# A change to a kernel

A Trainium2 kernel in Tile for eight cores. Each change is traced through the code before it is run; then its result is given, and at the end why.

## The inputs

From the reference program:

~~~python
kernel_name = 'mk_xattn_ffn_d1_seqx_r8_006601'
~~~

The reference program's inputs, by name, type and shape, before any split over the cores:

~~~text
x: bfloat16 [16, 128, 256]
ctx_1024: bfloat16 [16, 128, 128]
fside_BxSx2_0: bfloat16 [16, 128, 2]
L0_xattn_Wq: bfloat16 [256, 256]
L0_xattn_Wkv: bfloat16 [128, 512]
L0_xattn_Wout: bfloat16 [256, 256]
L0_xattn_bout: bfloat16 [256]
L0_ffn_gate_w: bfloat16 [32, 256]
L0_ffn_w_gate_up: bfloat16 [32, 256, 352]
L0_ffn_w_down: bfloat16 [32, 176, 256]
L0_ffn_ws_gate_up: bfloat16 [256, 704]
L0_ffn_ws_down: bfloat16 [352, 256]
~~~

## The kernel

This version passes the check below. Parts that the changes do not touch are left out, as marked.

~~~python
import numpy as np
import concourse.bass as bass
from concourse import mybir
F32 = mybir.dt.float32
BF = mybir.dt.bfloat16
I32 = mybir.dt.int32
AL = mybir.AluOpType
AF = mybir.ActivationFunctionType
AX = mybir.AxisListType
EN = mybir.EngineType
GROUPS = [list(range(8))]
P = 128
EPS = 1e-5
MAGIC = 12582912.0
SCALE = float(1 / np.sqrt(8.0))
BOUND = float(75.0 * np.sqrt(8.0))
def input_shard_spec():
    return {}
FLAG_AT = 0.5
def _bf16_bits(a):
    import ml_dtypes
    return np.asarray(a, dtype=np.float32).astype(ml_dtypes.bfloat16)
def _constants():
# ... lines 24 to 35 left out
    frq = np.tile([1.0, 0.01], (P, 1))
# ... lines 37 to 44 left out
def kernel(tc, ins, outs):
# ... lines 46 to 57 left out
    V, S, G, T = nc.vector, nc.scalar, nc.gpsimd, nc.tensor
# ... lines 59 to 64 left out
    ):
        def mm(shape=(P, 512), dt=F32):
            return pmm.tile(list(shape), dt, tag="mm", name="mmt")
        def st(shape=(P, 512), dt=F32):
            return pst.tile(list(shape), dt, tag="st", name="stt")
        def sb(shape, dt, name):
            return cp.tile(list(shape), dt, name=name)
        def slow_path():
# ... lines 73 to 105 left out
            def norm_rows(src, dst):
                V.bn_stats(s6[:], src)
                V.bn_aggr(mv[:], s6[:])
                V.tensor_scalar(ve[:], mv[:, 1:2], EPS, None, AL.add)
                G.tensor_tensor(rs[:], ve[:], epsn[:], AL.pow)
                V.tensor_scalar(dst, src, mv[:, 0:1], rs[:], AL.subtract, AL.mult)
            def transpose2(dst, src):
                p = mm((P, 2, P))
                for c in range(2):
                    T.transpose(p[:, c, :], src[:, c * P:(c + 1) * P], idf[:])
                V.tensor_copy(dst, p[:])
            with tc.For_i(0, 16, 1) as i:
# ... lines 118 to 152 left out
                po = pfin.tile([P, 512], F32, tag="fin", name="z_o")
# ... lines 154 to 251 left out
        with tc.manual_schedule(engines={EN.PE, EN.Activation, EN.DVE, EN.Pool, EN.SP}):
# ... lines 253 to 256 left out
            def own(dst, src, b):
                nc.sync.dma_start(out=dst[:, b, :], in_=src[:, b, bass.ds(pid, 1), :].rearrange("s e d -> s (e d)"))
# ... lines 259 to 275 left out
            br = sb((1, 256), BF, "br")
# ... lines 277 to 279 left out
            NL = cl.shape[1]
# ... lines 281 to 298 left out
            warm = sb((P, 512), BF, "warm")
# ... lines 300 to 306 left out
            vaug = sb((P, 2, 32, 9), BF, "vaug")
# ... lines 308 to 310 left out
            dm = sb((1, 1), F32, "dm")
            S.activation(dm[:], warm[0:1, 0:1], AF.Sin)
            ft = [pfin.tile([P, 512], F32, tag="fin", name="warmps"), True]
            def fill(n, w=128, to=None):
                t, flag = (to, True) if to is not None else ft
                for _ in range(n):
                    T.matmul(t[:, 512 - w:512], lhsT=warm[:, 0:128], rhs=warm[:, 0:w], start=flag, stop=flag)
            fill(8, 512)
            wqsw, wksw = sb((P, 2, 256), BF, "wqsw"), sb((P, 256), BF, "wksw")
            def pairswap(ap):
                return ap.rearrange("p (a two) -> p a two", two=2)[:, :, ::-1]
            def pairs(ap):
                return ap.rearrange("p (a two) -> p a two", two=2)
            m4f = sb((P, 4, P), BF, "m4f")
            G.tensor_copy(m4f[:], m4.unsqueeze(2).broadcast_to([P, 4, P]))
            G.tensor_copy(pairs(wqsw[:].rearrange("p c d -> p (c d)")), pairswap(wqt[:].rearrange("p c d -> p (c d)")))
            G.tensor_copy(pairs(wksw[:]), pairswap(wkvt[:, 0:256]))
            idf = sb((P, P), F32, "idf")
            G.tensor_copy(idf[:], idb)
            arg = sb((P, 2, 2, 2, 2), F32, "arg")
            argf = arg[:].rearrange("p c b a f -> p (c b a f)")
# ... lines 332 to 335 left out
            xT, ctT, mv1, rs1, ctab = [None] * 2, [None] * 2, [None] * 2, [None] * 2, [None] * 2
            pks, pqs, x2ps, x2s, rs2 = [None] * 2, [None] * 2, [None] * 2, [None] * 2, [None] * 2
            x2n = [sb((P, 256), BF, f"x2n{b}") for b in range(2)]
            wt_ = [sb((P, 32, P), BF, f"wt{b}") for b in range(2)]
            def stats1(src, name):
                s6 = sb((P, 6), F32, name + "s")
                V.bn_stats(s6[:], src)
                mv = sb((P, 2), F32, name + "m")
                V.bn_aggr(mv[:], s6[:])
                ve = sb((P, 1), F32, name + "v")
                V.tensor_scalar(ve[:], mv[:, 1:2], EPS, None, AL.add)
                rs = sb((P, 1), F32, name + "r")
                G.tensor_tensor(rs[:], ve[:], epsn[:], AL.pow)
                return mv, rs
            def transposed(src, n, name, pool):
                pt = pool((P, n, P), BF)
                for c in range(n):
                    T.transpose(pt[:, c, :], src[:, c * P:(c + 1) * P], idb)
                r = sb((P, n, P), BF, name)
                S.activation(r[:], pt[:], AF.Copy)
                return r
            def rowsT(w, n, name, pool):
                p1 = pool((n, P), BF)
                T.transpose(p1[:], w[:], idb)
                t1 = sb((n, P), BF, name)
                S.activation(t1[:], p1[:], AF.Copy)
                return t1
            def kproj(b, pk):
                for h in range(2):
                    for c, w in enumerate((wkvt, wksw)):
                        T.matmul(pk[:, (h * 2 + c) * P:(h * 2 + c + 1) * P], lhsT=w[:, h * P:(h + 1) * P], rhs=ctT[b][:, 0, :], start=True, stop=True)
                pks[b] = pk
            def vproj(b, pool):
                pv = pool((P, 256))
                T.matmul(pv[:], lhsT=ctT[b][:, 0, :], rhs=wkvt[:, 256:512], start=True, stop=True)
                S.activation(vaug[:, b, :, 0:8], pv[:].rearrange("p (h d) -> p h d", d=8), AF.Copy)
            def qproj_x(b, pool):
                pq = pool()
                for h in range(2):
                    for s, w in enumerate((wqt, wqsw)):
                        for c in range(2):
                            T.matmul(pq[:, (h * 2 + s) * P:(h * 2 + s + 1) * P], lhsT=w[:, c, h * P:(h + 1) * P], rhs=xT[b][:, c, :], start=(h + s + c) == 0, stop=False)
                pqs[b] = pq
            def qproj_m(b, t1):
                for h in range(2):
                    for s in range(2):
                        T.matmul(pqs[b][:, (h * 2 + s) * P:(h * 2 + s + 1) * P], lhsT=nch[32:34, s * 256 + h * P:s * 256 + (h + 1) * P], rhs=t1[32:34, :], start=False, stop=h + s == 2)
            def table(t1, b, pool, name):
                p2 = pool((P, 2, P))
                for c in range(2):
                    T.matmul(p2[:, c, :], lhsT=cxt[:, b, c, :], rhs=t1[0:32, :], start=True, stop=True)
                r = sb((P, 2, P), F32, name)
                S.activation(r[:], p2[:], AF.Copy)
                return r
            def qsplit(b):
                w = sb((P, 34), BF, f"qw{b}")
                V.tensor_copy(w[:, 32:33], mv1[b][:, 0:1])
                V.tensor_tensor(w[:, 33:34], mv1[b][:, 0:1], w[:, 32:33], AL.subtract)
                V.tensor_scalar(w[:, 0:16], cs[:], rs1[b][:], None, AL.mult)
                V.scalar_tensor_tensor(w[:, 16:32], cs[:], rs1[b][:], w[:, 0:16], AL.mult, AL.subtract)
                return w
            def rope_mul(ps, tab, h):
                tt = wp.tile([P, 2, P], F32, tag="ropet", name="ropet")
                V.tensor_tensor(tt[:], ps[:, h * 256:(h + 1) * 256].rearrange("p (c t) -> p c t", c=2), tab[:], AL.mult)
                return tt
            def rope_add(tt, h, dst, E=V):
                E.tensor_tensor(dst[:, h, :], tt[:, 0], tt[:, 1], AL.add)
            def low_part(E, tt, hi, lo, f32, h):
                E.tensor_tensor(f32[:, h, :], tt[:, 0], tt[:, 1], AL.add)
                E.tensor_tensor(lo[:, h, :], f32[:, h, :], hi[:, h, :], AL.subtract)
            def mask_heads(E, dst, src, h):
                E.tensor_tensor(dst[:, h], src[:, h, :].unsqueeze(1).broadcast_to([P, 4, P]), m4f[:], AL.mult)
            kx, qx = sb((P, 4), F32, "kx"), sb((P, 4), F32, "qx")
            def absmax(dst, b, src):
                V.tensor_reduce(dst[:, b * 2:b * 2 + 2], src[:], AX.X, AL.max, apply_absolute_value=True)
            def terms(b):
                return [(km[b], qs[b])] + ([(km[b], qls[b]), (kml[b], qs[b])] if b == 0 else [])
            def score(b, h, tile, i, n, j):
                kk, qq = terms(b)[n]
                T.matmul(tile[:, j * P:(j + 1) * P], lhsT=kk[32 * i:32 * i + 32, h, j, :], rhs=qq[32 * i:32 * i + 32, h, :], start=n == 0 and j == 0, stop=n == len(terms(b)) - 1 and j == 3, tile_position=(32 * i, 0))
            def scores_par(b, h):
                sts = [st() for _ in range(4)]
                for n in range(len(terms(b))):
                    for j in range(4):
                        for i in range(4):
                            score(b, h, sts[i], i, n, j)
                return sts
            def scores_pair(b, h, i0):
                sts = [st() for _ in range(2)]
                for n in range(len(terms(b))):
                    for j in range(4):
                        for i in range(2):
                            score(b, h, sts[i], i0 + i, n, j)
                return sts
            def exp1(b, h, i, tile):
                hh = h * 16 + i * 4
                S.activation(wt_[b][:, hh:hh + 4, :].rearrange("p h t -> p (h t)"), tile[:], AF.Exp, scale=SCALE)
            ops_, ats, recs, atTs = [None] * 2, [None] * 2, [None] * 2, [None] * 2
            def pv_mm(b, h, rng):
                for i in rng:
                    for j in range(4):
                        hd = h * 16 + i * 4 + j
                        T.matmul(ops_[b][:, hd, :], lhsT=wt_[b][:, hd, :], rhs=vaug[:, b, hd, :], start=True, stop=True)
            def norm(b, h):
                hs = slice(h * 16, h * 16 + 16)
                V.reciprocal(recs[b][:, hs], ops_[b][:, hs, 8])
                V.tensor_tensor(ats[b][:, hs, :], ops_[b][:, hs, 0:8], recs[b][:, hs].unsqueeze(2).broadcast_to([P, 16, 8]), AL.mult)
            def att_alloc(b):
                dt = F32 if b == 0 else BF
                ops_[b] = mm((P, 32, 9))
                ats[b], recs[b], atTs[b] = sb((P, 32, 8), dt, f"at{b}"), sb((P, 32), F32, f"rec{b}"), sb((P, 2, P), BF, f"atT{b}")
            def at_T(b, h, pool=None):
                pt = (pool or mm)((P, P), F32 if b == 0 else BF)
                T.transpose(pt[:], ats[b][:, h * 16:h * 16 + 16, :].rearrange("p h d -> p (h d)"), idf[:] if b == 0 else idb)
                return pt
            def x2_base(b, pa, first):
                T.matmul(pa, lhsT=idb, rhs=xt[:, b, :], start=first, stop=False)
                T.matmul(pa, lhsT=onesb[0:1, :], rhs=br[:], start=False, stop=False)
                x2ps[b] = pa
            def x2_att(b, h):
                T.matmul(x2ps[b], lhsT=atTs[b][:, h, :], rhs=woutt[:, h, :], start=False, stop=h == 1)
            sac = [sb((88, 4, P), BF, f"sac{b}") for b in range(2)]
            def shared_up(xTn, half, tile):
                for n, off in enumerate((0, 352)):
                    for f in range(2):
                        for c in range(2):
                            o = off + (half * 2 + f) * 88
                            T.matmul(tile[0:88, (n * 2 + f) * P:(n * 2 + f + 1) * P], lhsT=wsgut[:, c, o:o + 88], rhs=xTn[:, c, :], start=c == 0, stop=c == 1)
            def shared_tanh(b, half, tile):
                th = sb((88, 256), F32, f"sth{b}{half}")
                S.activation(th[:], tile[0:88, 0:256], AF.Tanh, scale=0.5)
                return th
            def shared_act(b, half, tile, th):
                V.scalar_tensor_tensor(th[:], th[:], 1.0, tile[0:88, 0:256], AL.add, AL.mult)
                V.scalar_tensor_tensor(sac[b][:, half * 2:half * 2 + 2, :].rearrange("p f t -> p (f t)"), th[:], 0.5, tile[0:88, 256:512], AL.mult, AL.mult)
            def shared_down(b, fin, first):
                for f in range(4):
                    T.matmul(fin, lhsT=sac[b][:, f, :], rhs=wsdnt[:, f, :], start=(f == 0 and first), stop=f == 3)
            V.tensor_tensor(arg[:, 1], pos[:].unsqueeze(3).broadcast_to([P, 2, 2, 2]), frq.unsqueeze(1).unsqueeze(1).broadcast_to([P, 2, 2, 2]), AL.mult)
            V.tensor_scalar(arg[:, 0], arg[:, 1], float(np.pi / 2), None, AL.add)
            V.tensor_scalar(rn[:], argf, float(1 / (2 * np.pi)), MAGIC, AL.mult, AL.add)
            V.tensor_scalar(rn[:], rn[:], MAGIC, float(2 * np.pi), AL.subtract, AL.mult)
            V.tensor_tensor(rn[:], argf, rn[:], AL.subtract)
            V.tensor_scalar(rn[:], rn[:], 3.1415925, -3.1415925, AL.min, AL.max)
            pc = st((34, 256))
            for c in range(2):
                T.matmul(pc[:], lhsT=onesb[:, 0:34], rhs=wqt[:, c, :], start=c == 0, stop=c == 1)
            S.activation(nch[32:34, 0:256], pc[32:34], AF.Copy, scale=-1.0)
            xT[0] = transposed(xt[:, 0, :], 2, "xT0", st)
            S.activation(cs[:], rn[:], AF.Sin)
            mv1[0], rs1[0] = stats1(xt[:, 0, :], "ln10")
            ktw = sb((P, 32), BF, "ktw")
            V.tensor_copy(ktw[:, 0:16], cs[:])
            V.tensor_tensor(ktw[:, 16:32], cs[:], ktw[:, 0:16], AL.subtract)
            ctT[0] = transposed(ct[:, 0, :], 1, "ctT0", st)
            pk0 = mm()
            qproj_x(0, mm)
            kt = rowsT(ktw, 32, "ktT", st)
            kproj(0, pk0)
            gtT, gtm = sb((P, 2, 32), BF, "gtT"), sb((P, 2, 32), BF, "gtm")
            pgt = st((P, 2, 32), BF)
            ktab0 = table(kt, 0, st, "ktab0")
            for c in range(2):
                T.transpose(pgt[:, c, :], gt[:, c * P:(c + 1) * P], idb[0:32, 0:32])
            S.activation(pairs(nch[32:34, 256:512]), pairswap(pc[32:34]), AF.Copy, scale=-1.0)
            qw0 = qsplit(0)
            fill(2, 256)
            kh0, k32, kl0 = sb((P, 2, P), BF, "kh0"), sb((P, 2, P), F32, "k32"), sb((P, 2, P), BF, "kl0")
            km[0], kml[0] = sb((P, 2, 4, P), BF, "km0"), sb((P, 2, 4, P), BF, "kml0")
            kmx[0] = kh0
            qt0 = rowsT(qw0, 34, "qtT0", st)
            S.activation(gtT[:], pgt[:], AF.Copy)
            S.activation(gtm[:], pgt[:], AF.Copy, scale=-1.0 / 256)
            qproj_m(0, qt0)
            tk0 = rope_mul(pks[0], ktab0, 0)
            tk1 = rope_mul(pks[0], ktab0, 1)
            rope_add(tk0, 0, kh0)
            low_part(G, tk0, kh0, kl0, k32, 0)
            mask_heads(G, kml[0], kl0, 0)
            qtab0 = table(qt0, 0, mm, "qtab0")
            ctT[1] = transposed(ct[:, 1, :], 1, "ctT1", st)
            ktab1 = table(kt, 1, st, "ktab1")
            xT[1] = transposed(xt[:, 1, :], 2, "xT1", st)
            S.activation(dm[:], warm[0:1, 0:1], AF.Exp)
            qh0, q32, ql0 = sb((P, 2, P), BF, "qh0"), sb((P, 2, P), F32, "q32"), sb((P, 2, P), BF, "ql0")
            qs[0], qls[0] = qh0, ql0
            mask_heads(V, km[0], kh0, 0)
            tq0 = rope_mul(pqs[0], qtab0, 0)
            rope_add(tk1, 1, kh0)
            rope_add(tq0, 0, qh0)
            low_part(V, tq0, qh0, ql0, q32, 0)
            vproj(0, mm)
            fill(2, 256)
            low_part(G, tk1, kh0, kl0, k32, 1)
            mask_heads(G, kml[0], kl0, 1)
            s0 = scores_par(0, 0)
            tq1 = rope_mul(pqs[0], qtab0, 1)
            mask_heads(V, km[0], kh0, 1)
            rope_add(tq1, 1, qh0)
            low_part(V, tq1, qh0, ql0, q32, 1)
            for i in range(4):
                exp1(0, 0, i, s0[i])
            pgc = mm((P, 2, 32))
            kproj(1, mm())
            for c in range(2):
                T.matmul(pgc[:, c, :], lhsT=idb, rhs=gtT[:, c, :], start=c == 0, stop=False)
                for d in range(2):
                    T.matmul(pgc[:, c, :], lhsT=onesb, rhs=gtm[:, d, :], start=False, stop=c + d == 2)
            pw = mm((P, 2, 2, P), BF)
            for a in range(2):
                for c in range(2):
                    T.transpose(pw[:, c, a, :], woutt[:, a, c * P:(c + 1) * P], idb)
            fill(1, 256)
            s1 = scores_pair(0, 1, 0)
            exp1(0, 1, 0, s1[0])
            exp1(0, 1, 1, s1[1])
            gcT, gch, gcl = sb((P, 2, 32), F32, "gcT"), sb((P, 2, 32), BF, "gch"), sb((P, 2, 32), BF, "gcl")
            V.tensor_copy(gcT[:], pgc[:])
            V.tensor_copy(gch[:], pgc[:])
            G.tensor_tensor(gcl[:], gcT[:], gch[:], AL.subtract)
            woT = sb((P, 2, 2, P), BF, "woT")
            V.tensor_copy(woT[:], pw[:])
            mv1[1], rs1[1] = stats1(xt[:, 1, :], "ln11")
            kh1, qh1 = sb((P, 2, P), BF, "kh1"), sb((P, 2, P), BF, "qh1")
            km[1] = sb((P, 2, 4, P), BF, "km1")
            kmx[1], qs[1] = kh1, qh1
            tk0 = rope_mul(pks[1], ktab1, 0)
            tk1 = rope_mul(pks[1], ktab1, 1)
            s1 += scores_pair(0, 1, 2)
            exp1(0, 1, 2, s1[2])
            exp1(0, 1, 3, s1[3])
            qw1 = qsplit(1)
            rope_add(tk0, 0, kh1, G)
            rope_add(tk1, 1, kh1, G)
            for h in range(2):
                mask_heads(G, km[1], kh1, h)
            G.tensor_copy(wi[:, :, :, 0:2], ix2.unsqueeze(2).broadcast_to([P, 8, 4, 2]))
            att_alloc(0)
            pv_mm(0, 0, range(4))
            norm(0, 0)
            wg2, bTb, bT = sb((P, 2, 32), F32, "wg2"), sb((P, 2, P), BF, "bTb"), sb((P, 2), BF, "bT")
            pw2 = st((P, 2, 32))
            for a in range(2):
                for i, g in enumerate((gch, gcl)):
                    for c in range(2):
                        T.matmul(pw2[:, a, :], lhsT=woT[:, c, a, :], rhs=g[:, c, :], start=(i + c + a) == 0, stop=(i + c + a) == 3)
            pbt = st((P, 2, 2), BF)
            for c in range(2):
                T.transpose(pbt[:, c, 0:1], br[:, c * P:(c + 1) * P], idb[0:1, 0:1])
            V.tensor_copy(wg2[:], pw2[:])
            V.tensor_copy(bT[:], pbt[:, :, 0])
            V.tensor_copy(bTb[:], bT[:].unsqueeze(2).broadcast_to([P, 2, P]))
            pv_mm(0, 1, range(1))
            fill(2, 256)
            pv_mm(0, 1, range(1, 2))
            fill(1, 256)
            fb = pfin.tile([P, 512], F32, tag="fin", name="lgx2")
            lg, pa0 = fb[:, 0:32], fb[:, 128:384]
            ft[0], ft[1] = fb, False
            sel = sb((P, 32), F32, "sel")
            V.tensor_copy(sel[:], zt)
            x2all = sb((P, 2, 8, P), BF, "x2all")
            iotm = sb((P, P, 8), BF, "iotm")
            mall, wall = sb((P, 8, 4), BF, "mall"), sb((P, 8, 4), BF, "wall")
            oall = [sb((P, 8, 256), BF, f"oall{b}") for b in range(2)]
            with tc.collective(replica_groups=GROUPS, shared_outs=[x2all[:], mall[:], wall[:], tka[:], yall[:], oall[0][:], oall[1][:]], sems=10) as cc:
                sx0, sx1, sm, sw, stk, sy0, sy1, so1, so0a, so0b = cc.sems
                atF = sb((P, 2, P), F32, "atF")
                pv_mm(0, 1, range(2, 4))
                norm(0, 1)
                pts = [at_T(0, 0, st)]
                for i, g in enumerate((gch, gcl)):
                    for j, w in enumerate((xT[0], bTb)):
                        for c in range(2):
                            T.matmul(lg, lhsT=w[:, c, :], rhs=g[:, c, :], start=(i + j + c) == 0, stop=False)
                x2_base(0, pa0, False)
                fill(1, 128)
                pts.append(at_T(0, 1, st))
                for h in range(2):
                    V.tensor_copy(atF[:, h, :], pts[h][:])
                    S.activation(atTs[0][:, h, :], pts[h][:], AF.Copy)
                T.matmul(lg, lhsT=atF[:, 0, :], rhs=wg2[:, 0, :], start=False, stop=False)
                x2_att(0, 0)
                qt1 = rowsT(qw1, 34, "qtT1", mm)
                fill(4, 128)
                pts.append(at_T(0, 1, st))
                V.tensor_copy(atF[:, 1, :], pts[1][:])
                S.activation(atTs[0][:, 1, :], pts[1][:], AF.Copy)
                fill(4, 128)
                T.matmul(lg, lhsT=atF[:, 1, :], rhs=wg2[:, 1, :], start=False, stop=False)
                x2_att(0, 1)
                qproj_x(1, mm)
                qproj_m(1, qt1)
                qtab1 = table(qt1, 1, mm, "qtab1")
                vproj(1, mm)
                ft[0], ft[1] = st(), True
                gmx, g8, t8 = sb((P, 8), F32, "gmx"), sb((P, 8), F32, "g8"), sb((P, 8), F32, "t8")
                k8, mk = sb((P, 8), I32, "k8"), sb((P, 32), BF, "mk")
                lgv = lg.rearrange("p (g e) -> p g e", e=4)
                V.tensor_reduce(gmx[:], lgv, AX.X, AL.max)
                s6 = sb((P, 6), F32, "ln20s")
                V.bn_stats(s6[:], pa0)
                V.max(g8[:], gmx[:])
                mv2, ve2, rs2[0] = sb((P, 2), F32, "ln20m"), sb((P, 1), F32, "ln20v"), sb((P, 1), F32, "ln20r")
                V.bn_aggr(mv2[:], s6[:])
                V.tensor_scalar(k8[:], gmx[:], g8[:, 2:3], None, AL.is_ge)
                V.tensor_scalar(ve2[:], mv2[:, 1:2], EPS, None, AL.add)
                V.copy_predicated(sel[:].rearrange("p (g e) -> p g e", e=4), k8[:].unsqueeze(2).broadcast_to([P, 8, 4]), lgv)
                G.tensor_tensor(rs2[0][:], ve2[:], epsn[:], AL.pow)
                tq0 = rope_mul(pqs[1], qtab1, 0)
                V.max(t8[:], sel[:])
                rope_add(tq0, 0, qh1)
                V.tensor_scalar(mk[:], sel[:], t8[:, 5:6], None, AL.is_ge)
                cc.remote_dma_broadcast_einops(mall[:], mk[:], remote_sem=sm, rearrange="R p (S f) -> S p R f")
                x2s[0] = sb((P, 256), F32, "x2_0")
                S.activation(x2s[0][:], pa0, AF.Copy)
                for c in range(2):
                    V.tensor_scalar(x2n[0][:, c * P:(c + 1) * P], pa0[:, c * P:(c + 1) * P], mv2[:, 0:1], rs2[0][:], AL.subtract, AL.mult)
                    cc.remote_dma_broadcast_einops(x2all[:, c], x2n[0][:, c * P:(c + 1) * P], remote_sem=(sx0, sx1)[c], repeat="R p f -> S p R f")
                nb, es, er = sb((P, 1), F32, "nb"), sb((P, 1), F32, "es"), sb((P, 1), F32, "er")
                ew, wg = sb((P, 32), F32, "ew"), sb((P, 32), BF, "wg")
                V.tensor_scalar(nb[:], t8[:, 0:1], rs2[0][:], -1.0, AL.mult, AL.mult)
                fill(9, 128)
                s2 = scores_par(1, 0)
                exp1(1, 0, 0, s2[0])
                cc.wait_inc(sm, 16, acquire=[mall[:]])
                tq1 = rope_mul(pqs[1], qtab1, 1)
                rope_add(tq1, 1, qh1)
                S.activation(ew[:], sel[:], AF.Exp, bias=nb[:], scale=rs2[0][:], accum_out=es[:])
                pp_ = mm()
                pp = pp_[:, 0:32].rearrange("p (b e) -> p b e", e=4)
                fill(3, 128, pp_)
                T.matmul(pp, lhsT=ust, rhs=mall[:], start=True, stop=False)
                T.matmul(pp, lhsT=nI, rhs=mall[:], start=False, stop=False)
                for b in range(7):
                    T.matmul(pp[:, b + 1:8, :], lhsT=onesb, rhs=mall[:, b, :].unsqueeze(1).broadcast_to([P, 7 - b, 4]), start=False, stop=b == 6)
                x2nT0 = transposed(x2n[0], 2, "x2nT0", mm)
                up0 = [pfin.tile([P, 512], F32, tag="fin", name="up0"), None]
                shared_up(x2nT0, 0, up0[0])
                psm = sb((P, 8, 4), BF, "psm")
                absmax(kx, 0, kh0)
                absmax(kx, 1, kh1)
                absmax(qx, 0, qh0)
                V.tensor_scalar(psm[:], pp, 1000.0, None, AL.add)
                D = sb((P, 8, 48, 4), BF, "D")
                for b in range(0, 8, 2):
                    V.tensor_tensor(D[:, b:b + 2], io48.unsqueeze(1).broadcast_to([P, 2, 48, 4]), psm[:, b:b + 2].unsqueeze(2).broadcast_to([P, 2, 48, 4]), AL.is_equal)
                    if b == 0:
                        V.reciprocal(er[:], es[:])
                        V.tensor_scalar(wg[:], ew[:], er[:], 8.0, AL.mult, AL.mult)
                        cc.remote_dma_broadcast_einops(wall[:], wg[:], remote_sem=sw, rearrange="R p (S f) -> S p R f")
                cc.wait_inc(sx0, 16, acquire=[x2all[:, 0]])
                cc.wait_inc(sx1, 16, acquire=[x2all[:, 1]])
                cc.wait_inc(sw, 16, acquire=[wall[:]])
                G.tensor_copy(iotm[:], iot.unsqueeze(2).broadcast_to([P, P, 8]))
                G.tensor_copy(wi[:, :, :, 2], wall[:])
                for i in range(1, 4):
# ... lines 693 to 698 left out
                def gather(c):
                    for b in range(8):
                        T.matmul(pgx[c][:, 0:192], lhsT=x2all[:, c, b, :], rhs=D[:, b].rearrange("p s e -> p (s e)"), start=b == 0, stop=b == 7)
                fill(4, 256, pgx[0])
                absmax(qx, 1, qh1)
                gather(0)
                gather(1)
                V.tensor_copy(xg[:, 0, :], pgx[0][:, 0:192])
                V.tensor_copy(xg[:, 1, :], pgx[1][:, 0:192])
                th0 = [None] * 2
                th0[0] = shared_tanh(0, 0, up0[0])
                shared_act(0, 0, up0[0], th0[0])
                s3 += scores_pair(1, 1, 2)
                exp1(1, 1, 2, s3[2])
# ... lines 713 to 718 left out
                xs = xg[:].rearrange("p c (s e) -> p c s e", e=4)
                ptk = mm()
                fill(3, 256, ptk)
                pes, sgs, pys = [], [], []
                for pr in range(2):
                    pe = st((88, 2, 4, 48))
                    for sd in range(2):
                        e = pr * 2 + sd
                        for f in range(4):
                            for c in range(2):
                                T.matmul(pe[:, sd, f, :], lhsT=wgut[:, e, c, f * 88:(f + 1) * 88], rhs=xs[:, c, :, e], start=c == 0, stop=c == 1)
                    pes.append(pe)
                    sg = sb((88, 2, 2, 48), F32, f"esg{pr}")
                    S.activation(sg[:], pe[:, :, 0:2, :], AF.Tanh, scale=0.5)
                    sgs.append(sg)
                for pr in range(2):
                    for sd in range(2):
                        for b in range(8):
                            T.matmul(ptk[64 * sd:64 * sd + 48, pr * 3:pr * 3 + 3], lhsT=D[:, b, :, pr * 2 + sd], rhs=wi[:, b, pr * 2 + sd, :], start=b == 0, stop=b == 7, tile_position=(0, 64 * sd))
                T.matmul(ptk[0:16, 8:12], lhsT=hind, rhs=kq[:], start=True, stop=True)
                def expert_act(pr):
                    V.scalar_tensor_tensor(sgs[pr][:], sgs[pr][:], 1.0, pes[pr][:, :, 0:2, :], AL.add, AL.mult)
                    V.tensor_tensor(ac[:, pr], sgs[pr][:], pes[pr][:, :, 2:4, :], AL.mult)
                def expert_down(pr):
                    py = st()
                    for sd in range(2):
                        for kc in range(2):
                            T.matmul(py[64 * sd:64 * sd + 48, 0:256], lhsT=ac[:, pr, sd, kc, :], rhs=wdnt[:, pr * 2 + sd, kc, :], start=kc == 0, stop=kc == 1, tile_position=(0, 64 * sd))
                    pys.append(py)
                def expert_out(pr):
                    V.tensor_scalar(yt[0:48, pr, :], pys[pr][0:48, 0:256], wsl[0:48, pr:pr + 1], None, AL.mult)
                    S.activation(yt[64:112, pr, :], pys[pr][64:112, 0:256], AF.Copy, scale=wsl[64:112, pr:pr + 1])
                    for o0 in (0, 64):
                        cc.remote_dma_broadcast_einops(yall[o0:o0 + 48, pr], yt[o0:o0 + 48, pr], remote_sem=(sy0, sy1)[pr], repeat="R p f -> S p R f")
                att_alloc(1)
                pv_mm(1, 0, range(4))
                up0[1] = mm()
                expert_act(0)
                expert_down(0)
                pv_mm(1, 1, range(4))
                ptk3 = ptk[:, 0:6].rearrange("p (q k) -> p q k", k=3)
                V.tensor_reduce(kqm[:], ptk[0:16, 8:12], AX.X, AL.max)
                for o0 in (0, 64):
                    V.tensor_copy(wsl[o0:o0 + 48, :], ptk3[o0:o0 + 48, :, 2])
                V.tensor_scalar(tks[0:16, 2:3], kqm[:], BOUND, None, AL.is_le)
                expert_act(1)
                expert_down(1)
                shared_up(x2nT0, 1, up0[1])
                for o0 in (0, 64):
                    V.tensor_reduce(tks[o0:o0 + 48, 0:2], ptk3[o0:o0 + 48, :, 0:2], AX.X, AL.add)
                for o0 in (0, 64):
                    cc.remote_dma_broadcast_einops(tka[o0:o0 + 48], tks[o0:o0 + 48], remote_sem=stk, repeat="R p f -> S p R f")
                expert_out(0)
                expert_out(1)
                for h in range(2):
                    norm(1, h)
                    pt = at_T(1, h)
                    S.activation(atTs[1][:, h, :], pt[:], AF.Copy)
                th0[1] = shared_tanh(0, 1, up0[1])
                cc.wait_inc(stk, 32, acquire=[tka[:]])
                rel = sb((P, 2, 8), BF, "rel")
                DT = sb((P, 2, P, 8), BF, "DT")
                def dt(pr):
                    for g in range(2):
                        V.tensor_tensor(DT[:, pr, g * 64:g * 64 + 64, :], iotm[:, g * 64:g * 64 + 64, :], rel[:, pr, :].unsqueeze(1).broadcast_to([P, 64, 8]), AL.is_equal)
                V.tensor_scalar(rel[:], tka[:, :, 0:2].rearrange("p r a -> p a r"), rcol[:], None, AL.subtract)
                dt(0)
                dt(1)
                shared_act(0, 1, up0[1], th0[1])
                pa1 = mm((P, 256))
                x2_base(1, pa1[:], True)
                x2_att(1, 0)
                x2_att(1, 1)
                mv3, rs2[1] = stats1(pa1[:], "ln21")
                V.tensor_scalar(x2n[1][:], pa1[:], mv3[:, 0:1], rs2[1][:], AL.subtract, AL.mult)
                x2s[1] = sb((P, 256), F32, "x2_1")
                S.activation(x2s[1][:], pa1[:], AF.Copy)
                fin0 = pfin.tile([P, 512], F32, tag="fin", name="fin0")
                cc.wait_inc(sy0, 32, acquire=[yall[:, 0]])
                cc.wait_inc(sy1, 32, acquire=[yall[:, 1]])
                for pr in range(2):
                    for r in range(8):
                        T.matmul(fin0[:, 0:256], lhsT=DT[:, pr, :, r], rhs=yall[:, pr, r, :], start=(pr + r == 0), stop=False)
                shared_down(0, fin0[:, 0:256], False)
                of0 = sb((P, 256), BF, "of0")
                V.tensor_tensor(of0[:], fin0[:, 0:256], x2s[0][:], AL.add)
                for p0, sem in ((0, so0a), (64, so0b)):
                    cc.remote_dma_broadcast_einops(oall[0][p0:p0 + 64], of0[p0:p0 + 64], remote_sem=sem, repeat="R p f -> S p R f")
                x2nT1 = transposed(x2n[1], 2, "x2nT1", mm)
                up1 = [st(), st()]
                shared_up(x2nT1, 0, up1[0])
                shared_up(x2nT1, 1, up1[1])
                th1 = [shared_tanh(1, half, up1[half]) for half in range(2)]
                for half in range(2):
                    shared_act(1, half, up1[half], th1[half])
                fin1 = mm((P, 256))
                shared_down(1, fin1[:], True)
                fl = sb((P, 8, 3), BF, "fl")
                V.tensor_scalar(fl[:, :, 0:2], tka[:, :, 0:2], 0.0, flm[:, 0:1], AL.is_equal, AL.mult)
                V.tensor_scalar(fl[:, :, 2], tka[:, :, 2], 1.0, flm[:, 1:2], AL.is_lt, AL.mult)
                pfl = mm((1, 24))
                T.matmul(pfl[:], lhsT=onesb[:, 0:1], rhs=fl[:], start=True, stop=True)
                flf, fli = sb((1, 1), F32, "flf"), sb((1, 1), I32, "fli")
                V.tensor_reduce(flf[:], pfl[:], AX.X, AL.max)
                V.tensor_scalar(fli[:], flf[:], FLAG_AT, None, AL.is_ge)
                of1 = sb((P, 256), BF, "of1")
                V.tensor_tensor(of1[:], fin1[:], x2s[1][:], AL.add)
                cc.remote_dma_broadcast_einops(oall[1][:], of1[:], remote_sem=so1, repeat="R p f -> S p R f")
                cc.wait_inc(so0a, 16, acquire=[oall[0][0:64]])
                cc.wait_inc(so0b, 16, acquire=[oall[0][64:128]])
                cc.wait_inc(so1, 16, acquire=[oall[1][:]])
            ov = out.rearrange("(two e) s d -> s two e d", two=2)
            for p0 in (0, 64):
                nc.sync.dma_start(out=ov[p0:p0 + 64, 0], in_=oall[0][p0:p0 + 64])
            nc.sync.dma_start(out=ov[:, 1], in_=oall[1][:])
        flag = nc.values_load(fli[0:1, 0:1], min_val=0, max_val=1)
        with tc.If(flag > 0):
            slow_path()
~~~

## The check

Each version is built for the chip and then run in the instruction-level simulator with its race detector on. The run must end, and the outputs must be finite and agree with the reference within bounds. A version can fail by a data race, a semaphore race, a deadlock, NaN or inf, wrong values, a read of memory that it has not written, or a refusal by the build. The simulator fills memory that was never written with NaN and refuses most reads of bytes that still belong to an earlier tile. Tile gives a tile its slot at its first write; tiles of one tag take their slots in the order in which the code first writes them, while other ready work may be reordered; a deadlock over slots is found when the kernel is built. The race detector takes semaphore waits and drains, with what follows from them, as order. Queue order serves between TensorE's matmuls and transposes, except in the row-tile case below; on another engine it does not order a compute instruction's write after an earlier compute instruction's read, whatever the distance. It also counts as data races, when nothing orders them, two engines on one PSUM bank and 32-partition quadrant, reads included; two matmuls from different row tiles of one tiling mode into one bank and quadrant; and two Pool instructions in which different Q7 cores both read or both write the same 16 partitions, the cores being counted from each operand's start partition. A wait on an engine's compute instruction covers its earlier compute instructions. Most reads of SBUF or PSUM bytes last written under another tensor's name are refused, padding included.

## Change 1, to the kernel above

~~~diff
--- before.py
+++ after.py
@@ -435,14 +435,14 @@
                 for i in rng:
                     for j in range(4):
                         hd = h * 16 + i * 4 + j
-                        T.matmul(ops_[b][:, hd, :], lhsT=wt_[b][:, hd, :], rhs=vaug[:, b, hd, :], start=True, stop=True)
+                        T.matmul(ops_[b][h][:, hd % 16, :], lhsT=wt_[b][:, hd, :], rhs=vaug[:, b, hd, :], start=True, stop=True)
             def norm(b, h):
                 hs = slice(h * 16, h * 16 + 16)
-                V.reciprocal(recs[b][:, hs], ops_[b][:, hs, 8])
-                V.tensor_tensor(ats[b][:, hs, :], ops_[b][:, hs, 0:8], recs[b][:, hs].unsqueeze(2).broadcast_to([P, 16, 8]), AL.mult)
-            def att_alloc(b):
+                V.reciprocal(recs[b][:, hs], ops_[b][h][:, :, 8])
+                V.tensor_tensor(ats[b][:, hs, :], ops_[b][h][:, :, 0:8], recs[b][:, hs].unsqueeze(2).broadcast_to([P, 16, 8]), AL.mult)
+            def att_alloc(b, p1):
                 dt = F32 if b == 0 else BF
-                ops_[b] = mm((P, 32, 9))
+                ops_[b] = [mm((P, 16, 9)), p1((P, 16, 9))]
                 ats[b], recs[b], atTs[b] = sb((P, 32, 8), dt, f"at{b}"), sb((P, 32), F32, f"rec{b}"), sb((P, 2, P), BF, f"atT{b}")
             def at_T(b, h, pool=None):
                 pt = (pool or mm)((P, P), F32 if b == 0 else BF)
@@ -468,6 +468,12 @@
             def shared_act(b, half, tile, th):
                 V.scalar_tensor_tensor(th[:], th[:], 1.0, tile[0:88, 0:256], AL.add, AL.mult)
                 V.scalar_tensor_tensor(sac[b][:, half * 2:half * 2 + 2, :].rearrange("p f t -> p (f t)"), th[:], 0.5, tile[0:88, 256:512], AL.mult, AL.mult)
+            def shared_silu(b, half, tile):
+                sg = sb((88, 256), F32, f"ssg{b}{half}")
+                S.activation(sg[:], tile[0:88, 0:256], AF.Silu)
+                return sg
+            def shared_mul(b, half, tile, sg):
+                V.tensor_tensor(sac[b][:, half * 2:half * 2 + 2, :].rearrange("p f t -> p (f t)"), sg[:], tile[0:88, 256:512], AL.mult)
             def shared_down(b, fin, first):
                 for f in range(4):
                     T.matmul(fin, lhsT=sac[b][:, f, :], rhs=wsdnt[:, f, :], start=(f == 0 and first), stop=f == 3)
@@ -545,8 +551,12 @@
             for a in range(2):
                 for c in range(2):
                     T.transpose(pw[:, c, a, :], woutt[:, a, c * P:(c + 1) * P], idb)
+            pbt = mm((P, 2, 2), BF)
+            for c in range(2):
+                T.transpose(pbt[:, c, 0:1], br[:, c * P:(c + 1) * P], idb[0:1, 0:1])
             fill(1, 256)
             s1 = scores_pair(0, 1, 0)
+            fill(2, 256)
             exp1(0, 1, 0, s1[0])
             exp1(0, 1, 1, s1[1])
             gcT, gch, gcl = sb((P, 2, 32), F32, "gcT"), sb((P, 2, 32), BF, "gch"), sb((P, 2, 32), BF, "gcl")
@@ -555,6 +565,9 @@
             G.tensor_tensor(gcl[:], gcT[:], gch[:], AL.subtract)
             woT = sb((P, 2, 2, P), BF, "woT")
             V.tensor_copy(woT[:], pw[:])
+            bTb, bT = sb((P, 2, P), BF, "bTb"), sb((P, 2), BF, "bT")
+            V.tensor_copy(bT[:], pbt[:, :, 0])
+            V.tensor_copy(bTb[:], bT[:].unsqueeze(2).broadcast_to([P, 2, P]))
             mv1[1], rs1[1] = stats1(xt[:, 1, :], "ln11")
             kh1, qh1 = sb((P, 2, P), BF, "kh1"), sb((P, 2, P), BF, "qh1")
             km[1] = sb((P, 2, 4, P), BF, "km1")
@@ -570,21 +583,16 @@
             for h in range(2):
                 mask_heads(G, km[1], kh1, h)
             G.tensor_copy(wi[:, :, :, 0:2], ix2.unsqueeze(2).broadcast_to([P, 8, 4, 2]))
-            att_alloc(0)
+            att_alloc(0, st)
             pv_mm(0, 0, range(4))
             norm(0, 0)
-            wg2, bTb, bT = sb((P, 2, 32), F32, "wg2"), sb((P, 2, P), BF, "bTb"), sb((P, 2), BF, "bT")
+            wg2 = sb((P, 2, 32), F32, "wg2")
             pw2 = st((P, 2, 32))
             for a in range(2):
                 for i, g in enumerate((gch, gcl)):
                     for c in range(2):
                         T.matmul(pw2[:, a, :], lhsT=woT[:, c, a, :], rhs=g[:, c, :], start=(i + c + a) == 0, stop=(i + c + a) == 3)
-            pbt = st((P, 2, 2), BF)
-            for c in range(2):
-                T.transpose(pbt[:, c, 0:1], br[:, c * P:(c + 1) * P], idb[0:1, 0:1])
             V.tensor_copy(wg2[:], pw2[:])
-            V.tensor_copy(bT[:], pbt[:, :, 0])
-            V.tensor_copy(bTb[:], bT[:].unsqueeze(2).broadcast_to([P, 2, P]))
             pv_mm(0, 1, range(1))
             fill(2, 256)
             pv_mm(0, 1, range(1, 2))
@@ -609,7 +617,7 @@
                         for c in range(2):
                             T.matmul(lg, lhsT=w[:, c, :], rhs=g[:, c, :], start=(i + j + c) == 0, stop=False)
                 x2_base(0, pa0, False)
-                fill(1, 128)
+                fill(6, 128)
                 pts.append(at_T(0, 1, st))
                 for h in range(2):
                     V.tensor_copy(atF[:, h, :], pts[h][:])
@@ -627,7 +635,6 @@
                 qproj_x(1, mm)
                 qproj_m(1, qt1)
                 qtab1 = table(qt1, 1, mm, "qtab1")
-                vproj(1, mm)
                 ft[0], ft[1] = st(), True
                 gmx, g8, t8 = sb((P, 8), F32, "gmx"), sb((P, 8), F32, "g8"), sb((P, 8), F32, "t8")
                 k8, mk = sb((P, 8), I32, "k8"), sb((P, 32), BF, "mk")
@@ -642,11 +649,11 @@
                 V.tensor_scalar(ve2[:], mv2[:, 1:2], EPS, None, AL.add)
                 V.copy_predicated(sel[:].rearrange("p (g e) -> p g e", e=4), k8[:].unsqueeze(2).broadcast_to([P, 8, 4]), lgv)
                 G.tensor_tensor(rs2[0][:], ve2[:], epsn[:], AL.pow)
-                tq0 = rope_mul(pqs[1], qtab1, 0)
                 V.max(t8[:], sel[:])
-                rope_add(tq0, 0, qh1)
                 V.tensor_scalar(mk[:], sel[:], t8[:, 5:6], None, AL.is_ge)
                 cc.remote_dma_broadcast_einops(mall[:], mk[:], remote_sem=sm, rearrange="R p (S f) -> S p R f")
+                tq0 = rope_mul(pqs[1], qtab1, 0)
+                rope_add(tq0, 0, qh1)
                 x2s[0] = sb((P, 256), F32, "x2_0")
                 S.activation(x2s[0][:], pa0, AF.Copy)
                 for c in range(2):
@@ -655,7 +662,7 @@
                 nb, es, er = sb((P, 1), F32, "nb"), sb((P, 1), F32, "es"), sb((P, 1), F32, "er")
                 ew, wg = sb((P, 32), F32, "ew"), sb((P, 32), BF, "wg")
                 V.tensor_scalar(nb[:], t8[:, 0:1], rs2[0][:], -1.0, AL.mult, AL.mult)
-                fill(9, 128)
+                fill(16, 128)
                 s2 = scores_par(1, 0)
                 exp1(1, 0, 0, s2[0])
                 cc.wait_inc(sm, 16, acquire=[mall[:]])
@@ -669,6 +676,7 @@
                 T.matmul(pp, lhsT=nI, rhs=mall[:], start=False, stop=False)
                 for b in range(7):
                     T.matmul(pp[:, b + 1:8, :], lhsT=onesb, rhs=mall[:, b, :].unsqueeze(1).broadcast_to([P, 7 - b, 4]), start=False, stop=b == 6)
+                vproj(1, mm)
                 x2nT0 = transposed(x2n[0], 2, "x2nT0", mm)
                 up0 = [pfin.tile([P, 512], F32, tag="fin", name="up0"), None]
                 shared_up(x2nT0, 0, up0[0])
@@ -735,6 +743,7 @@
                     for sd in range(2):
                         for b in range(8):
                             T.matmul(ptk[64 * sd:64 * sd + 48, pr * 3:pr * 3 + 3], lhsT=D[:, b, :, pr * 2 + sd], rhs=wi[:, b, pr * 2 + sd, :], start=b == 0, stop=b == 7, tile_position=(0, 64 * sd))
+                S.activation(dm[:], warm[0:1, 0:1], AF.Silu)
                 T.matmul(ptk[0:16, 8:12], lhsT=hind, rhs=kq[:], start=True, stop=True)
                 def expert_act(pr):
                     V.scalar_tensor_tensor(sgs[pr][:], sgs[pr][:], 1.0, pes[pr][:, :, 0:2, :], AL.add, AL.mult)
@@ -750,9 +759,8 @@
                     S.activation(yt[64:112, pr, :], pys[pr][64:112, 0:256], AF.Copy, scale=wsl[64:112, pr:pr + 1])
                     for o0 in (0, 64):
                         cc.remote_dma_broadcast_einops(yall[o0:o0 + 48, pr], yt[o0:o0 + 48, pr], remote_sem=(sy0, sy1)[pr], repeat="R p f -> S p R f")
-                att_alloc(1)
+                att_alloc(1, mm)
                 pv_mm(1, 0, range(4))
-                up0[1] = mm()
                 expert_act(0)
                 expert_down(0)
                 pv_mm(1, 1, range(4))
@@ -763,7 +771,9 @@
                 V.tensor_scalar(tks[0:16, 2:3], kqm[:], BOUND, None, AL.is_le)
                 expert_act(1)
                 expert_down(1)
+                up0[1] = st()
                 shared_up(x2nT0, 1, up0[1])
+                fill(4, 256, ptk)
                 for o0 in (0, 64):
                     V.tensor_reduce(tks[o0:o0 + 48, 0:2], ptk3[o0:o0 + 48, :, 0:2], AX.X, AL.add)
                 for o0 in (0, 64):
@@ -774,17 +784,17 @@
                     norm(1, h)
                     pt = at_T(1, h)
                     S.activation(atTs[1][:, h, :], pt[:], AF.Copy)
-                th0[1] = shared_tanh(0, 1, up0[1])
+                th0[1] = shared_silu(0, 1, up0[1])
                 cc.wait_inc(stk, 32, acquire=[tka[:]])
                 rel = sb((P, 2, 8), BF, "rel")
                 DT = sb((P, 2, P, 8), BF, "DT")
-                def dt(pr):
+                def dt(pr, E):
                     for g in range(2):
-                        V.tensor_tensor(DT[:, pr, g * 64:g * 64 + 64, :], iotm[:, g * 64:g * 64 + 64, :], rel[:, pr, :].unsqueeze(1).broadcast_to([P, 64, 8]), AL.is_equal)
+                        E.tensor_tensor(DT[:, pr, g * 64:g * 64 + 64, :], iotm[:, g * 64:g * 64 + 64, :], rel[:, pr, :].unsqueeze(1).broadcast_to([P, 64, 8]), AL.is_equal)
                 V.tensor_scalar(rel[:], tka[:, :, 0:2].rearrange("p r a -> p a r"), rcol[:], None, AL.subtract)
-                dt(0)
-                dt(1)
-                shared_act(0, 1, up0[1], th0[1])
+                dt(0, V)
+                dt(1, V)
+                shared_mul(0, 1, up0[1], th0[1])
                 pa1 = mm((P, 256))
                 x2_base(1, pa1[:], True)
                 x2_att(1, 0)
@@ -808,9 +818,9 @@
                 up1 = [st(), st()]
                 shared_up(x2nT1, 0, up1[0])
                 shared_up(x2nT1, 1, up1[1])
-                th1 = [shared_tanh(1, half, up1[half]) for half in range(2)]
+                th1 = [shared_silu(1, half, up1[half]) for half in range(2)]
                 for half in range(2):
-                    shared_act(1, half, up1[half], th1[half])
+                    shared_mul(1, half, up1[half], th1[half])
                 fin1 = mm((P, 256))
                 shared_down(1, fin1[:], True)
                 fl = sb((P, 8, 3), BF, "fl")
@@ -831,6 +841,6 @@
             for p0 in (0, 64):
                 nc.sync.dma_start(out=ov[p0:p0 + 64, 0], in_=oall[0][p0:p0 + 64])
             nc.sync.dma_start(out=ov[:, 1], in_=oall[1][:])
-        flag = nc.values_load(fli[0:1, 0:1], min_val=0, max_val=1)
+            flag = nc.values_load(fli[0:1, 0:1], min_val=0, max_val=1)
         with tc.If(flag > 0):
             slow_path()
~~~

### Trace

1. Hunks in order.
- `pv_mm`, `norm`, `att_alloc`: the `(P, 32, 9)` tile becomes two `(P, 16, 9)` tiles, the second from `p1`.
- New `shared_silu` and `shared_mul`, SBUF tiles `ssg{b}{half}`.
- `pbt` moves to tag `mm`, after `pw`; `fill(2, 256)` is added; `bT`, `bTb` are copied earlier.
- `att_alloc(0, st)`; the old `pbt` is removed.
- `fill(1, 128)` becomes `fill(6, 128)`, and 9 becomes 16.
- `vproj(1, mm)` moves after the `pp` matmuls.
- `rope_mul`/`rope_add` of `tq0` move after the `mk` broadcast.
- A dummy Silu on `dm` is added.
- `att_alloc(1, mm)`; `up0[1]` moves from `mm` to `st`; `fill(4, 256, ptk)` is added.
- Half 1 of b=0 and both halves of b=1 use Silu.
- `dt(pr, E)` is called with V.
- `values_load` moves inside `manual_schedule`.

2. Slot counts. The pool sizes are in omitted lines. `scores_par` interleaves writes to four `st` tiles, so `st` has at least 4 banks. `fin` needs at least 1. The old code holds `ptk`, `ops_[1]` and `up0[1]` together, so `mm` needs 3. PSUM has 8 banks, so 4 + 3 + 1 is forced.

3. Split indices. For h=0, i=0, j=0, hd=0 and the slice is `ops_[b][0][:, 0, :]`. For h=0, i=3, j=3, hd=15 gives slice 15 of tile 0. For h=1, i=0, hd=16 and `hd % 16` = 0 in tile 1; the last is hd=31, slice 15. `norm` reads all 16 slices and column 8 of the same tile, while `recs` and `ats` keep `hs`. Each matmul writes 9 columns with `start=True`, which clears bits but leaves neighbouring data. 144 fp32 fit one bank.

4. `pbt = mm((P, 2, 2), BF)`. Is there a slot? At its first write the `mm` tiles in use are `pgc` (copied later), `pks[1]` (read by `rope_mul` later) and `pw` (copied to `woT` later). That is three, so `pbt` is the fourth on three slots. PE must wait for one release. The first to come is `pgc`, after `V.tensor_copy(gcT[:], pgc[:])` and `V.tensor_copy(gch[:], pgc[:])`. Does DVE reach those without PE work beyond `pbt`? DVE has ahead of them `rope_mul(pqs[0], qtab0, 1)`, `mask_heads(V, km[0], kh0, 1)`, `rope_add` and `low_part(V, tq1, ...)`. These read `pqs[0]`, `qtab0`, `kh0`, all made from PE results issued before `pbt`. `pgc` needs `gtT` and `gtm`, copied earlier by ScalarE. PE stalls, DVE copies, the slot frees and PE goes on. There is no cycle, although this is a wait on readers coded later.

5. `pbt` contents. Each transpose writes `pbt[:, c, 0:1]`, one bf16. The Trainium skill's page "PSUM — Partial Sum Buffer" says a last slot without a partner is paired with zero; that lands in `pbt[:, c, 1]`, which nobody reads. The read `pbt[:, :, 0]` covers written elements. `br` reaches the transposes through a tracked tensor. `bT` and `bTb` are written before the `lg` matmuls read `bTb`.

6. `att_alloc(0, st)`. `ops_[0][0]` takes an `mm` slot after `pgc`, `pks[1]`, `pw` and `pbt` have had all their readers coded. `ops_[0][1]` is first written at `pv_mm(0, 1, range(1))`, after `pw2`. The `s1` tiles are freed by their Exp readers. Next on `st` come `at_T(0, 0, st)`, `at_T(0, 1, st)` and the unread third one: with `ops_[0][1]` that is four at most, and the second transpose already needs `norm(0, 1)`, which is the last reader of `ops_[0][1]`. Then `ft[0]` has only `fill(16, 128)` as its user before `scores_par(1, 0)` claims four slots. Enough.

7. Fills into `fb`. `ft[1]` is False, width 128, columns 384:512. `lg` is 0:32 and `pa0` is 128:384, so extra fills touch neither. The first `lg` matmul with `start` true cleared the bank, so the first fill overwrites and later ones add finite values that nothing reads. No start flag intervenes to drop partial sums of `lg` or `pa0`.

8. `vproj(1, mm)` after `pp`. The `mm` order is now `qt1`, `pq`, `qtab1`'s tile, `pp_`, `pv`, `x2nT0`. At `pv` the tile of `qtab1` has been copied by ScalarE and `pqs[1]` has its last reader, `tq1`, already coded. `x2nT0` then finds `pp_` live, `pv` live only until its ScalarE copy, and a free slot. ScalarE reaches that copy after `exp1(1, 0, 0, ...)` and the `ew` Exp, neither needing later PE work. `vaug[:, 1]` is written well before `pv_mm(1, 0, ...)`.

9. Moving `tq0`. It reads `pqs[1]` and `qtab1`, both ready, and `rope_add` writes `qh1[:, 0]` before `scores_par(1, 0)`. `V.max(t8[:], sel[:])` and `mk` do not use it. The order of broadcasts on `sm`, `sx0`, `sx1` stays, and no semaphore count changes.

10. `att_alloc(1, mm)`. Live `mm` tiles are `ptk`, `ops_[1][0]`, `ops_[1][1]`: three, since `up0[1]` left. `at_T(1, 0)` needs `norm(1, 0)` first, which frees `ops_[1][0]`; `ptk` is free after the `tks` reduce. Closed.

11. `up0[1] = st()`. Earlier `st` tiles: `pes[0]`, `pes[1]`, `pys[0]`, `pys[1]`. Both `pes` tiles have their last readers in `expert_act(0)` and `expert_act(1)`, coded before. So `up0[1]` takes one of those slots. `up1` later needs two more; `pys` are freed by `expert_out`, and `up0[1]` by `shared_mul`.

12. `fill(4, 256, ptk)` with `start=True` over columns 256:512. Do the reads of `ptk3` that follow survive? Bits are cleared, not data, and no group in `ptk` is still open: the `hind` matmul was the last. Columns 0:6 and 8:12 stay. Could PE collide with DVE in that bank? Both accesses are in one tile, and same-tile pairs on one bank are serialised: `kqm` and `wsl` reads, then fills, then `tks` reduces. None of these DVE reads waits for work behind the fills.

13. Silu arithmetic. Old: (tanh(g/2)+1)·g·0.5·u, which is g·sigmoid(g)·u. New: Silu(g)·u. Same value. Half 0 of b=0 still pairs `shared_tanh` with `shared_act`. `shared_mul` has one PSUM input, `tile[0:88, 256:512]`, and one SBUF input, so the one-PSUM-input rule holds; the bf16 output is in SBUF. "ScalarE: Activation LUTs" in the Trainium skill lists Silu, so the function is legal. `warm` and `dm` are old tensors; the dummy only overwrites `dm`. `sac[b]` is still fully written, halves 0:2 and 2:4.

14. `flag = nc.values_load(fli[0:1, 0:1], ...)` inside the manual block. `fli` is written by DVE in `V.tensor_scalar(fli[:], flf[:], FLAG_AT, ...)` earlier in code, and the load is a tracked reader at the end of every engine's stream. No engine's earlier work depends on it. `tc.If(flag > 0)` follows as before. The Trainium skill does not say how a register load behaves in this block; the printed lines show no broken dependency.

15. Weighing. Shapes, writers, start flags and semaphore counts close. The riskiest new access is the first write of `pbt` on a full `mm` tag; it closes on the `gcT` and `gch` copies of `pgc`, which need nothing from PE after `pbt`. Residual risk is a slot cycle in the build there, then the register load's new place. The forecast is a pass.

Verdict before the run: it passes the check (chance of passing: 77 in 100).

### Result

The version passed the check.

## Why change 1 passed

A near version deadlocked:

~~~text
concourse.bass_interp.DeadlockException: Deadlock detected!
Tile mmt_915 (needed by I-950, InstMatmult from kernel.py::463) is waiting for a slot of tag 'mm' of pool 'pmm' (bufs=3); all of that tag's slots are held by mmt_818, mmt_894, mmt_895.
If the tiles on a line above must be live at the same time, raise bufs= for their tag or give some of them another tag.
Core 0, ins I-951, InstMatmult from kernel.py::463 deadlocked waiting for instruction I-950, InstMatmult from kernel.py::463 to start in instruction I-951
Core 0, ins I-952, InstMatmult from kernel.py::463 deadlocked waiting for instruction I-951, InstMatmult from kernel.py::463 to start in instruction I-952
[cut]
~~~

From that version to this one:

~~~diff
--- before.py
+++ after.py
@@ -762,5 +762,4 @@
                 att_alloc(1, mm)
                 pv_mm(1, 0, range(4))
-                up0[1] = mm()
                 expert_act(0)
                 expert_down(0)
@@ -773,4 +772,5 @@
                 expert_act(1)
                 expert_down(1)
+                up0[1] = st()
                 shared_up(x2nT0, 1, up0[1])
                 fill(4, 256, ptk)
~~~

The easiest place to break was the second up-projection tile of batch 0. After the split, `att_alloc(1, mm)` gives `ops_[1]` two `mm` tiles, which with `ptk` fill the tag (bufs=3, by the message). In the near version `up0[1] = mm()` was a fourth. The blamed line 463 is the matmul in `shared_up`, placed by the diff's hunk header for `shared_act`. The pending `mmt_915` is thus `up0[1]`. The holders are, by code order, `ptk` and the two `ops_[1]` tiles.

The cycle there: `shared_up` waits for a slot. `fill(4, 256, ptk)` stands behind it on TensorE. The `tks` reduces read `ptk3` in the bank that the fill writes, so they wait for it. On VectorE `norm(1, h)`, the last reader of the `ops_[1]` tiles, comes after those reduces. The reduces are also the last readers of `ptk`. No slot can come free.

Now `up0[1] = st()` is first written after `pes[0]`, `pes[1]`, `pys[0]`, `pys[1]`. The `pes` slots are released by `expert_act(0)` and `expert_act(1)`, coded before `shared_up` and needing nothing behind it. In the original kernel `ops_[1]` was one tile, so `ptk`, it and `up0[1]` made exactly three. The message states the first half of the rule, that a tile needs a free slot of its tag; the cycle above gives the second, that its holders' last readers must not all wait behind it.

On a chip. No chip run of this version is shown, and a pass in the simulator leaves that open.

The trace in hindsight. The forecast was right. Steps 10 and 11 decided it: three live `mm` tiles "since `up0[1]` left", and `pes` slots released by readers "coded before". No step that the pass rests on is false. Step 12 listed "`kqm` and `wsl` reads, then fills, then `tks` reduces", which is half of the near version's cycle, but did not join it to `norm(1, h)`. Step 15 ranked `pbt` as the riskiest access; the near version's run points to `up0[1]` instead. The pass settles the slot doubt on `pbt`, and the place of `values_load`, which step 14 closed partly on a guess about the block. Step 2 rested on unseen pool sizes; its 3 for `mm` is confirmed by the message, but its argument did not force it: in the old code no fill stood between, so with two slots `up0[1]` could have waited for the `tks` reduces to release `ptk`, as step 4 lets `pbt` wait for later-coded readers. Steps 10 and 11 follow left-out lines, whose tiles they take as released.

To carry over. When a change splits one PSUM tile into two of the same tag, recount the tiles live at the next first write, and follow each holder's last reader through its engine's queue, including reads made to wait by a fill added behind the new tile.
